# A change to a kernel

A Trainium2 kernel in raw Bass. Each change is traced through the code before it is run; then its result is given, and at the end why.

## The inputs

From the reference program:

~~~python
kernel_name = 'mk_conv_attn_hybrid_d2_conv_nhwc256_r4_748602'
~~~

The reference program's inputs, by name, type and shape:

~~~text
x: float32 [8, 16, 16, 64]
L0_conv_om_kernel: float32 [3, 3, 64, 27]
L0_conv_om_bias: float32 [27]
L0_conv_kernel: float32 [576, 64]
L0_conv_bias: float32 [1, 1, 1, 64]
L1_attn_ln_gamma: float32 [64]
L1_attn_ln_beta: float32 [64]
L1_attn_f_in_proj_w: float32 [256, 64]
L1_attn_f_conv_w: float32 [128, 1, 4]
L1_attn_f_conv_b: float32 [128]
L1_attn_f_x_proj_w: float32 [48, 128]
L1_attn_f_dt_proj_w: float32 [128, 16]
L1_attn_f_dt_proj_b: float32 [128]
L1_attn_f_A_log: float32 [128, 16]
L1_attn_f_D: float32 [128]
L1_attn_f_out_proj_w: float32 [64, 128]
L1_attn_b_in_proj_w: float32 [256, 64]
L1_attn_b_conv_w: float32 [128, 1, 4]
L1_attn_b_conv_b: float32 [128]
L1_attn_b_x_proj_w: float32 [48, 128]
L1_attn_b_dt_proj_w: float32 [128, 16]
L1_attn_b_dt_proj_b: float32 [128]
L1_attn_b_A_log: float32 [128, 16]
L1_attn_b_D: float32 [128]
L1_attn_b_out_proj_w: float32 [64, 128]
L1_ffn_W_gat: float32 [64, 16]
L1_ffn_att_src: float32 [4, 4]
L1_ffn_att_dst: float32 [4, 4]
L1_ffn_b_gat: float32 [16]
L1_ffn_ln_gamma: float32 [16]
L1_ffn_ln_beta: float32 [16]
L1_ffn_W1: float32 [4, 64, 128]
L1_ffn_b1: float32 [4, 128]
L1_ffn_W2: float32 [4, 128, 64]
L1_ffn_b2: float32 [4, 64]
L1_ffn_edge_index: int32 [2, 262144]
~~~

## The kernel

This version passes the check below. Parts that the changes do not touch are left out, as marked.

~~~python
from contextlib import ExitStack
import concourse.bass as bass
from concourse import mybir
P = 128
BATCH, HEIGHT, WIDTH, C = 8, 16, 16, 64
SEQ = HEIGHT * WIDTH
T = BATCH * SEQ
NT = T // P
K2 = 9
OM = 3 * K2
OMW = 32
DI, DS, DTR, TAPS = 128, 16, 16, 4
SEQP = SEQ + 2 * (TAPS - 1)
HALF = T // 2
EDGES = 262144
EPP = EDGES // P
# ... lines 17 to 23 stand in the diff
ROUNDS = CAP // 8
OMQ = 4
TPQ = NT // OMQ
POOL_TAPS = 5
NPO = T // P
# ... lines 29 to 37 left out
LW = 32
BIG = 1.0e30
# ... lines 40 to 46 left out
AX = mybir.AxisListType.X
class Link:
    def __init__(self, eng, sem):
        self.eng, self.sem, self.n = eng, sem, 0
    def __call__(self, ins):
        self.go(ins)
        self.wait()
    def go(self, ins):
        self.n += 1
        ins.then_inc(self.sem, 1)
    def wait(self):
        self.eng.wait_ge(self.sem, self.n)
def program(nc, a, out):
    with ExitStack() as ctx:
# ... lines 61 to 64 left out
        ps = ctx.enter_context(nc.psum_tensor("ps", [P, 8, 512], F32))
# ... lines 66 to 76 left out
        ident = sb("ident", [P, P])
# ... lines 78 to 86 left out
        iota_n = sb("iota_n", [P, P], BF16)
        tri = sb("tri", [P, P], BF16)
        sel = sb("sel", [96, 32], BF16)
        iota_j = sb("iota_j", [P, NPO])
# ... lines 91 to 98 left out
        vec = [sb(f"vec{d}", [P, 3]) for d in range(2)]
# ... lines 100 to 103 left out
        neg_a = [sb(f"neg_a{d}", [P, DS]) for d in range(2)]
        diag_d = [sb(f"diag_d{d}", [P, P]) for d in range(2)]
# ... lines 106 to 123 left out
        keys = sb("keys", [P, EPP + CAP])
        comp = keys[:, EPP:EPP + CAP]
        hi_b = sb("hi_b", [P, EPP], BF16)
# ... lines 127 to 130 left out
        owner_b = sb("owner_b", [P, CAP], BF16)
# ... lines 132 to 135 left out
        base_b = sb("base_b", [P, P], BF16)
        ell = sb("ell", [P, 2, W])
        ell_i = sb("ell_i", [P, 3, W], I32)
        src_idx = sb("src_idx", [P, W], I32)
        jslot = sb("jslot", [P, 2, W])
        pen = sb("pen", [P, NPO, W])
        hist_s = sb("hist_s", [P, LO])
        cnt4 = sb("cnt4", [P, 4, NPO])
        cnt = sb("cnt", [P, NPO])
        nleft = sb("nleft", [P, 2])
        nleft_i = sb("nleft_i", [1, 2], I32)
# ... lines 147 to 168 left out
        ar = Arena("arena", 26800)
        one_hi = ar(HI * HCH, BF16).rearrange("p (v e) -> p v e", v=HI)
        one_lo = ar(LO * HCH, BF16).rearrange("p (v e) -> p v e", v=LO)
        s_buf = [ar(K2 * SEQ).rearrange("p (k y x) -> p k y x", k=K2, x=WIDTH)]
# ... lines 173 to 186 stand in the diff
        x0_at = ar.top
        xs, zs, dtv, uu = ([ar(T)] for _ in range(4))
        bc3 = [ar(T, BF16) for _ in range(2)]
        loop_at = ar.top
# ... lines 191 to 193 left out
        x1_at = ar.top
        for x in (xs, zs, dtv, uu):
            x.append(ar(T))
        ar.top = loop_at
# ... lines 198 to 209 stand in the diff
        hid = [ar(HID * 8) for _ in range(2)]
        assert ar.top <= x0_at + 2 * T
        ar.top = x0_at + 2 * T
        a_e, b_e = (ar(HEADS * NPO * W).rearrange("p (h j w) -> p h j w", h=HEADS, j=NPO) for _ in range(2))
# ... lines 214 to 217 left out
        ar.top = x1_at
# ... lines 219 to 229 left out
        ar.top = x1_at + T
        prod = ar(HE * NPO * WC_MAX)
        ar.top = x1_at + 2 * T
# ... lines 233 to 237 left out
        br = Arena("arena2", 10528)
        xpad = br(BATCH * (HEIGHT + 2) * (WIDTH + 2)).rearrange("p (b y x) -> p b y x", b=BATCH, x=WIDTH + 2)
        xc = br(T, parts=C).rearrange("p (b q) -> p b q", b=BATCH)
        wx = br(NT * K2 * WIDTH).rearrange("p (t k x) -> p t k x", t=NT, k=K2)
        xn2 = wx.rearrange("p t k x -> p (t k x)")[:, 0:NT * 2 * C].rearrange("p (t r c) -> p t r c", t=NT, r=2)
# ... lines 243 to 256 stand in the diff
        nb_t = br(ROW * WC_MAX)
        res_d = nc.dram_tensor("res_scratch", [T, C], F32).ap()
        tab_d = nc.dram_tensor("node_rows", [T, ROW], F32).ap()
        cnt_d = nc.dram_tensor("hist_scratch", [4, T], F32).ap()
        left_d = nc.dram_tensor("left_scratch", [1, P * (ROW + 1)], F32).ap()
        names = """x_in edge_in wconv_in gb_in wmamba_in cw_in wffn_in att_in pool_step xdup_in ident_ready const_ready dve_step act_step
            xt_ready stats_ready pair_ready var_ready std_ready gn_ready xhat_ready xhat2_ready xc_ready
            ompad_ready omt_psum omt_ready om_ready om_read off_ready abs_step wx_ready
            hat_ready s_ready s2_ready st_psum st_ready xk_psum xk_ready conv_out t1_ready
            onehot_ready onehot_used hist_ready hist_out hist_back
            ln_var ln_std res_ready res_out res_back xn_ready xn2_ready xnt_psum xnt_ready taps_ready
# ... lines 268 to 274 stand in the diff
        s = {n: sem(n) for n in names}
        block = ctx.enter_context(nc.Block())
        PRE = ("f_", "b_")
        edge_v = a["edges"].rearrange("r (p e) -> r p e", p=P)
        @block.sync
        def _(sp):
            x_tiles = a["x"].rearrange("(t p) c -> p t c", p=P)
            for r in range(2):
                sp.dma_start(x_dup[:, :, r, :], x_tiles).then_inc(s["xdup_in"], 16)
# ... lines 284 to 287 left out
            sp.dma_start(b_om[:], a["om_bias"].to_broadcast([P, OM])).then_inc(s["wconv_in"], 16)
            sp.dma_start(w_cv[:], a["kernel"].rearrange("(k c) n -> c k n", c=C)).then_inc(s["wconv_in"], 16)
            sp.dma_start(b_cv[:], a["bias"]).then_inc(s["wconv_in"], 16)
            sp.dma_start(src_i, edge_v[0]).then_inc(s["edge_in"], 16)
            sp.dma_start(dst_i, edge_v[1]).then_inc(s["edge_in"], 16)
            sp.dma_start(x_tok[:], x_tiles).then_inc(s["x_in"], 16)
            for d, pre in enumerate(PRE):
                sp.dma_start(cw_b[d], a[pre + "conv_w"].to_broadcast([P, TAPS * DI])
                             .rearrange("p (k c) -> p k c", k=TAPS)).then_inc(s["cw_in"], 16)
                for r in range(2):
                    sp.dma_start(in_w[d][C * r:C * r + C, :], a[pre + "in_w"]).then_inc(s["cw_in"], 16)
            for d, pre in enumerate(PRE):
                sp.dma_start(vec[d][:], a[pre + "vec"]).then_inc(s["wmamba_in"], 16)
                sp.dma_start(xd_w[d][:], a[pre + "xd_w"]).then_inc(s["wmamba_in"], 16)
                for r in range(3):
                    sp.dma_start(xp_w[d][:, 32 * r:32 * r + 32], a[pre + "xp_w"][:, DTR:DTR + 2 * DS]).then_inc(s["wmamba_in"], 16)
                sp.dma_start(dp_w[d][:], a[pre + "dp_w"]).then_inc(s["wmamba_in"], 16)
                sp.dma_start(neg_a[d][:], a[pre + "a_log"]).then_inc(s["wmamba_in"], 16)
                sp.dma_start(o_w[d][:], a[pre + "o_w"]).then_inc(s["wmamba_in"], 16)
# ... lines 307 to 313 left out
            sp.dma_start(b2[:], a["b2"].to_broadcast([96, EXP * C])).then_inc(s["wffn_in"], 16)
            sp.dma_start(att[:].rearrange("p a n -> p (a n)"), a["att"].to_broadcast([P, 2 * HE])).then_inc(s["att_in"], 16)
            sp.dma_start(rows16[:].rearrange("p a n -> p (a n)"), a["rows16"].to_broadcast([P, 3 * HE])).then_inc(s["att_in"], 16)
            for g in range(NT // TPQ):
                sp.wait_ge(s["res_ready"], g + 1)
                sp.dma_start(res_d.rearrange("(t p) c -> p t c", p=P)[:, TPQ * g:TPQ * g + TPQ], x_tok[:, TPQ * g:TPQ * g + TPQ]).then_inc(s["res_out"], 16)
# ... lines 320 to 329 left out
            sp.dma_start(last[:], tab_d[LAST:T, :].to_broadcast([P, ROW])).then_inc(s["last_in"], 16)
# ... lines 331 to 337 left out
        def _(g):
# ... lines 339 to 342 left out
            g.sem_inc(s["ident_ready"], 1)
# ... lines 344 to 367 left out
            for part in range(3):
                k(g.affine_select(out=sel[:], in_=sel[:], compare_op=ALU.not_equal, fill=1.0, base=-32 * part,
                                  pattern=[[-1, 32]], channel_multiplier=1))
# ... lines 371 to 396 stand in the diff
                g.wait_ge(s["dt_ready"], d + 1)
                g.tensor_tensor(uu[d], dtv[d], xs[d], ALU.mult).then_inc(s["uu_ready"], 1)
            g.wait_ge(s["bc_ready"], 2)
            for blk in range(4):
                with g.Fori(0, DS // 2) as it:
                    for e in range(2):
                        n = it * 2 + (16 * blk + e)
                        g.wait_ge(s["scan_ready"], n + 3)
                        g.wait_ge(s["c_ready"], n + 2)
                        g.wait_ge(s["g_used"], n + 1)
                        g.tensor_tensor(gg[e], hh[e], cs[e], ALU.mult).then_inc(s["g_ready"], 1)
            g.sem_inc(s["pause_step"], 1)
            g.wait_ge(s["left_known"], 1)
            rounds = g.value_load(nleft_i[0:1, 0:1], min_val=0, max_val=EPP)
            with g.If(rounds > 0):
                g.wait_ge(s["tab_out"], 16)
                with g.Fori(0, rounds) as r:
                    with g.Fori(0, 8) as c:
# ... lines 415 to 427 left out
                        g.dma_start(left_all.rearrange("p e r -> p (e r)"), left_d.to_broadcast([P, P * (ROW + 1)])).then_inc(s["left_in"], 16)
                        g.wait_ge(s["left_in"], n * 16 + 16)
            g.wait_ge(s["tab_out"], 16)
            g.wait_ge(s["idx_ready"], 1)
            for w in range(W):
                g.indirect_dma_start(out=nb[:, w, :], out_offset=None, in_=tab_d,
                                     in_offset=bass.IndirectOffsetOnAxis(ap=src_idx[:, w:w + 1], axis=0)).then_inc(s[f"nb_in{sum(w >= x for x in W_AT[1:])}"], 16)
# ... lines 435 to 443 left out
        def _(pe):
# ... lines 445 to 450 left out
            pe.wait_ge(s["const_ready"], 1)
# ... lines 452 to 473 left out
            def xk_part(n):
                b, tau, hf = n // 4, (n // 2) % 2, n % 2
                if n >= 1:
                    pe.wait_ge(s["xk_ready"], n)
                pe.matmul(ps[:, 7, 0:288], xc[:, b, P * tau:P * tau + P],
                          w_cv[:].rearrange("p k n -> p (k n)")[:, 288 * hf:288 * hf + 288], start=True, stop=True).then_inc(s["xk_psum"], 1)
            def conv_tail(i):
                b = i // 2
                pe.wait_ge(s["st_ready"], 3 * i + 3)
                pe.wait_ge(s["xk_ready"], 4 * b + 4)
                if i >= 2:
                    pe.wait_ge(s["t1_ready"], i - 1)
# ... lines 486 to 488 left out
                pe.matmul(o, ones_f[:], b_cv[:], start=True, stop=False)
                for t in range(K2):
                    for tau in range(2):
# ... lines 492 to 507 stand in the diff
            for n in range(4):
                xk_part(n)
            for i in range(NT):
                pe.wait_ge(s["s_ready"], i + 1)
                pe.wait_ge(s["s2_ready"], i + 1)
                for q in range(3):
# ... lines 514 to 520 left out
                    m.then_inc(s["st_psum"], 1)
                if i < NT - 2:
                    xk_part(4 + 2 * i)
                if i:
# ... lines 525 to 540 stand in the diff
                m = pe.transpose(ps[:, i // 4, (i % 4) * P:(i % 4) * P + P], xn2[:, i].rearrange("p r c -> p (r c)"), ident[:])
                if i in (NT - TPQ - 1, NT - 1):
                    m.then_inc(s["xnt_psum"], 1)
# ... lines 544 to 549 stand in the diff
                for hf in range(2):
                    if d:
                        pe.wait_ge(s["rest_ready"], hf + 1)
                    for q in (2 * hf, 2 * hf + 1):
                        for j in range(TAPS // 2):
                            shift = 2 * j if d == 0 else TAPS + 1 - 2 * j
                            m = pe.matmul(ps[:, q, :], w_tap[d][:, j, :], xnt[:, 2 * q:2 * q + 2, shift:shift + SEQ],
                                          start=(j == 0), stop=(j == TAPS // 2 - 1))
# ... lines 558 to 563 stand in the diff
                    for q in (2 * hf, 2 * hf + 1):
                        m = pe.matmul(ps[:, 4 + q, :], in_w[d][0:C, DI:2 * DI], xnt[0:C, 2 * q:2 * q + 2, TAPS - 1:TAPS - 1 + SEQ],
                                      start=True, stop=True)
                    m.then_inc(s["z_psum"], 1)
            def project_bc_dt(d):
                for hf in range(2):
                    pe.wait_ge(s["xs_ready"], 2 * d + hf + 1)
                    for q in (2 * hf, 2 * hf + 1):
                        m = pe.matmul(ps[0:96, q, :], xp_w[d][:], xs[d][:, 512 * q:512 * q + 512], start=True, stop=True)
                    m.then_inc(s["dbc_psum"], 1)
                for hf in range(2):
                    if d == 0:
                        pe.wait_ge(s["z_ready"], hf + 1)
                    else:
                        pe.wait_ge(s["sp_abs"], hf + 1)
                        pe.wait_ge(s["sp_relu"], hf + 1)
                    for q in (2 * hf, 2 * hf + 1):
# ... lines 581 to 601 stand in the diff
            def rows(d, hf, i0, n, e):
                pe.wait_ge(s["scan_ready"], n + 1)
                for q in range(2):
                    m = pe.matmul(ps[:, 6 * e + q, :], sel[:, i0].to_broadcast([96, P]),
                                  bc3[d][0:96, hf * HALF + 512 * q:hf * HALF + 512 * q + 512], start=True, stop=True)
                m.then_inc(s["b_psum"], 1)
            def rows_c(d, hf, i0, n):
                pe.wait_ge(s["c_ready"], n + 1)
# ... lines 610 to 612 left out
                m.then_inc(s["c_psum"], 1)
            def add_state(n, e):
                pe.wait_ge(s["g_ready"], n + 3)
                for q in range(2):
                    m = pe.matmul(ps[:, 4 + q, :], ident[:], gg[e][:, 512 * q:512 * q + 512], start=False, stop=True, skip_group_check=True)
                m.then_inc(s["g_used"], 1)
# ... lines 619 to 625 left out
            pe.wait_ge(s["rest_ready"], 4)
            pe.wait_ge(s["diag_ready"], 2)
            first_rows(0)
            for blk in range(4):
# ... lines 630 to 633 left out
                if blk:
                    pe.wait_ge(s["yg_ready"], blk)
# ... lines 636 to 705 left out
        def _(act):
# ... lines 707 to 710 left out
            act.wait_ge(s["const_ready"], 1)
            act.wait_ge(s["gn_ready"], 1)
            for b in range(BATCH):
                f(xpad[C:P, b, 1:1 + HEIGHT, 0:WIDTH], ps[C:P, b // 2, (b % 2) * SEQ:(b % 2) * SEQ + SEQ].rearrange("p (y x) -> p y x", x=WIDTH),
                  ACT.Identity, scale=gnv[C:P, 1, b:b + 1], bias=gnv[C:P, 2, b:b + 1]).then_inc(s["xhat2_ready"], 1)
            act.wait_ge(s["xhat_ready"], BATCH)
            f(xc.rearrange("p b (y x) -> p b y x", x=WIDTH), xpad[0:C, :, 1:1 + HEIGHT, 1:1 + WIDTH], ACT.Copy).then_inc(s["xc_ready"], 1)
            f(pause[:, 3:4], ident[:, 0:1], ACT.Sigmoid)
            act.wait_ge(s["omt_psum"], 1)
            f(om_t, ps[:, 4, :], ACT.Copy).then_inc(s["omt_ready"], 1)
            def hats(q):
                ii = slice(TPQ * q, TPQ * q + TPQ)
                act.wait_ge(s["off_ready"], q + 1)
                f(wx[:, ii], wx[:, ii], ACT.Abs, bias=pl[:]).then_inc(s["abs_step"], 1)
                f(wy[:, ii], wy[:, ii], ACT.Abs, bias=ph[:]).then_inc(s["abs_step"], 1)
                act.wait_ge(s["abs_step"], 2 * q + 1)
                f(wx[:, ii], wx[:, ii], ACT.Relu, scale=-1.0, bias=1.0)
                act.wait_ge(s["abs_step"], 2 * q + 2)
                f(wy[:, ii], wy[:, ii], ACT.Relu, scale=-1.0, bias=1.0)
                f(msk[:, ii], om[:, ii, 2 * K2:OM], ACT.Sigmoid).then_inc(s["hat_ready"], 1)
            def xk_copy(n):
                b, tau, hf = n // 4, (n // 2) % 2, n % 2
                act.wait_ge(s["xk_psum"], n + 1)
                if b >= 2:
                    act.wait_ge(s["conv_out"], 2 * b - 2)
                f(xk[b % 2][:, tau, 288 * hf:288 * hf + 288], ps[:, 7, 0:288], ACT.Copy).then_inc(s["xk_ready"], 1)
            def ln_root(n):
                sl = slice(TPQ * (n // 2), TPQ * (n // 2) + TPQ)
                act.wait_ge(s["ln_var"], n + 1)
                f(lns[:, 4, sl], lns[:, 3, sl], ACT.Sqrt).then_inc(s["ln_std"], 1)
# ... lines 741 to 743 left out
            for i in range(NT):
                if i >= 2:
                    act.wait_ge(s["conv_out"], i - 1)
                for q in range(3):
                    n = 3 * i + q
                    act.wait_ge(s["st_psum"], n + 1)
                    f(s_t[i % 2][:, 6 * q:6 * q + 6, :].rearrange("p n q -> p (n q)"), banks(2 * (n % 2), 2)[:, 0:6 * P], ACT.Copy).then_inc(s["st_ready"], 1)
# ... lines 751 to 760 stand in the diff
            for part in range(2):
                sl = slice(0, NT - TPQ) if part == 0 else slice(NT - TPQ, NT)
                act.wait_ge(s["xn_ready"], 3 + part)
                f(xn2[:, sl, 0, :], x_tok[:, sl], ACT.Copy)
                f(xn2[:, sl, 1, :], x_tok[:, sl], ACT.Copy).then_inc(s["xn2_ready"], 1)
# ... lines 766 to 768 left out
            act.wait_ge(s["da_zero"], 1)
            for part in range(2):
                act.wait_ge(s["xnt_psum"], part + 1)
                bb = slice(0, 6) if part == 0 else slice(6, 8)
                for r in range(2):
                    rr = slice(C * r, C * r + C)
                    f(xnt[rr, bb, TAPS - 1 - r:TAPS - 1 - r + SEQ], ps[rr, 3 * part:3 + part, :].rearrange("p b n -> p (b n)").rearrange("p (b s) -> p b s", s=SEQ),
                      ACT.Identity, scale=gb[rr, 0:1], bias=gb[rr, 1:2]).then_inc(s["xnt_ready"], 1)
# ... lines 777 to 782 stand in the diff
            cols = [slice(HALF * hf, HALF * hf + HALF) for hf in range(2)]
            def silu_z(d):
# ... lines 785 to 787 left out
            for d in range(2):
                for hf in range(2):
                    act.wait_ge(s["xs_psum"], 2 * d + hf + 1)
                    f(xs[d][:, cols[hf]], banks(2 * hf, 2), ACT.Silu, bias=vec[d][:, 0:1]).then_inc(s["xs_ready"], 1)
                if d == 0:
                    silu_z(d)
                for hf in range(2):
                    act.wait_ge(s["dbc_psum"], 2 * d + hf + 1)
                    f(bc3[d][0:96, cols[hf]], banks(2 * hf, 2, 96), ACT.Copy).then_inc(s["hi_ready"], 1)
                if d:
                    act.wait_ge(s["dt_ready"], d)
                for hf in range(2):
                    act.wait_ge(s["dt_psum"], 2 * d + hf + 1)
                    if d == 0:
                        f(dtv[d][:, cols[hf]], banks(4 + 2 * hf, 2), ACT.Relu, bias=vec[d][:, 1:2]).then_inc(s["sp_relu"], 1)
                    f(sp_t[:, cols[hf]], banks(4 + 2 * hf, 2), ACT.Abs, bias=vec[d][:, 1:2]).then_inc(s["sp_abs"], 1)
                act.wait_ge(s["sp_abs"], 2 * d + 2)
                f(sp_t, sp_t, ACT.Exp, scale=-1.0).then_inc(s["sp_exp"], 1)
                act.wait_ge(s["sp_exp"], d + 1)
                f(uu[d], sp_t, ACT.Ln, bias=1.0).then_inc(s["sp_ln"], 1)
# ... lines 808 to 813 stand in the diff
                lo = 1 - d
                for hf in range(2):
                    blk, c0 = 2 * d + hf, hf * HALF
                    src = dtv[d][:, c0:c0 + HALF].rearrange("p (b s) -> p b s", s=SEQ)[:, :, lo:lo + SEQ - 1]
                    with act.Fori(0, DS // 2) as it:
                        for e in range(2):
                            n = it * 2 + (16 * blk + e)
                            act.wait_ge(s["scan_ready"], n + 1)
                            f(da[e].rearrange("p (b s) -> p b s", s=SEQ)[:, :, lo:lo + SEQ - 1], src, ACT.Exp,
                              scale=neg_a[d][:, bass.ds(it * 2 + e, 1)]).then_inc(s["da_ready"], 1)
                            act.wait_ge(s["c_psum"], n + 1)
                            act.wait_ge(s["g_ready"], n + 1)
                            f(cs[e], banks(2, 2), ACT.Copy).then_inc(s["c_ready"], 1)
            f(pause[:, 3:4], ident[:, 0:1], ACT.Sqrt)
            for q in range(2):
                act.wait_ge(s["dt2_psum"], q + 1)
                f(diff_t[:, 512 * q:512 * q + 512], ps[:, 4 + q, :], ACT.Copy).then_inc(s["dt2_ready"], 1)
            act.wait_ge(s["ln_var"], 9)
            f(lns[:, 4, :], lns[:, 3, :], ACT.Sqrt).then_inc(s["ln_std"], 1)
            for q in range(2):
                act.wait_ge(s["vt_psum"], q + 1)
                f(vt[:, 512 * q:512 * q + 512], ps[:, 6 + q, :], ACT.Copy).then_inc(s["vt_ready"], 1)
# ... lines 836 to 843 left out
            def experts_read(h):
                act.wait_ge(s["eo_psum"], EXP * h + EXP)
                for hf in range(2):
                    j0 = 8 * h + 4 * hf
                    f(eo[:, j0:j0 + 4].rearrange("p j e c -> p (j e c)"), banks(4 * hf, 2), ACT.Copy).then_inc(s["eo_read"], 1)
# ... lines 849 to 876 left out
        def _(v):
            k = Link(v, s["dve_step"])
            def bc(ap, axis, n):
                shape = list(ap.unsqueeze(axis).shape)
                shape[axis] = n
                return ap.unsqueeze(axis).to_broadcast(shape)
            tt, ts, stt = v.tensor_tensor, v.tensor_scalar, v.scalar_tensor_tensor
            v.sem_inc(s["c_ready"], 1)
            v.sem_inc(s["g_ready"], 2)
            v.sem_inc(s["g_used"], 2)
            v.sem_inc(s["scan_ready"], 2)
# ... lines 888 to 892 left out
            k.wait()
            for b in range(BATCH):
                k.go(v.bn_aggr(out=mv[:, b, :], in_=st6[:, b, :]))
            k.wait()
# ... lines 897 to 906 left out
            stt(out=gnv[:, 2, :], in0=gnm[:, :, 0], scalar=-1.0, in1=gnv[:, 1, :], op0=ALU.mult, op1=ALU.mult).then_inc(s["gn_ready"], 1)
            v.wait_ge(s["const_ready"], 1)
            for b in range(BATCH):
                ts(xpad[0:C, b, 1:1 + HEIGHT, 1:1 + WIDTH], ps[0:C, b // 2, (b % 2) * SEQ:(b % 2) * SEQ + SEQ].rearrange("p (y x) -> p y x", x=WIDTH),
                   gnm[0:C, b, 0:1], gnv[0:C, 1, b:b + 1], ALU.subtract, ALU.mult).then_inc(s["xhat_ready"], 1)
            k(ts(pi_tmp[:, 0:1], iota_pi[:], 4, None, ALU.arith_shift_right))
            k(ts(pi_tmp[:, 1:2], iota_pi[:], 15, None, ALU.bitwise_and))
            k(v.tensor_copy(ph[:], pi_tmp[:, 0:1]))
# ... lines 915 to 924 stand in the diff
                   b_om[:].unsqueeze(1).unsqueeze(1).to_broadcast([P, TPQ, OMQ, OM]), ALU.add).then_inc(s["om_read"], 1)
            def offsets(q):
                ii = slice(TPQ * q, TPQ * q + TPQ)
                for i2 in range(2):
                    jj = slice(TPQ * q + i2, TPQ * q + TPQ, 2)
                    k.go(tt(wy[:, jj], bc(om[:, jj, 0:2 * K2:2], 3, HEIGHT),
                            bc(iota_y[:, i2, :].rearrange("p (k y) -> p k y", k=K2), 1, TPQ // 2), ALU.add))
                tt(wx[:, ii], bc(om[:, ii, 1:2 * K2:2], 3, WIDTH), bc(iota_x[:], 1, TPQ), ALU.add).then_inc(s["off_ready"], 1)
            def masks(q):
                ii = slice(TPQ * q, TPQ * q + TPQ)
# ... lines 935 to 949 stand in the diff
            def norm(dst, src, diff, sq, st, n, width, out_sem):
                k(v.tensor_reduce(out=st[:, 0, :], in_=src, axis=AX, op=ALU.add))
# ... lines 952 to 959 left out
                if out_sem is None:
# ... lines 961 to 970 left out
            def ln_first(g):
                sl = slice(TPQ * g, TPQ * g + TPQ)
                center(sl, x_tok[:, sl])
            def ln_second(g):
                sl = slice(TPQ * g, TPQ * g + TPQ)
                v.wait_ge(s["ln_std"], 2 * g + 1)
                k(v.reciprocal(lns[:, 5, sl], lns[:, 4, sl]))
                k(tt(un, lnd, bc(lns[:, 5, sl], 2, C), ALU.mult))
                tt(x_tok[:, sl], x_tok[:, sl], un, ALU.add).then_inc(s["res_ready"], 1)
                center(sl, un)
            def ln_end(g):
                sl = slice(TPQ * g, TPQ * g + TPQ)
                v.wait_ge(s["ln_std"], 2 * g + 2)
                k(v.reciprocal(lns[:, 5, sl], lns[:, 4, sl]))
                v.wait_ge(s["res_out"], 16 * g + 16)
# ... lines 986 to 996 stand in the diff
                    else:
                        m = ts(one_lo[:, x - HI, 0:en], lo_b[:, e0:e0 + en], float(x - HI), None, ALU.is_equal)
                    if x < HI + LO - 1:
                        k.go(m)
                    else:
                        m.then_inc(s["onehot_ready"], 1)
            def extract(r):
                k(v.max(out=comp[:, 8 * r:8 * r + 8], in_=keys[:, 0:EPP]))
                k.go(v.match_replace(out=keys[:, 0:EPP], in_to_replace=comp[:, 8 * r:8 * r + 8], in_values=keys[:, 0:EPP], imm_value=0.0))
            def taps(i):
                if i >= 2:
# ... lines 1008 to 1040 stand in the diff
            k(v.tensor_copy(owner[:], int_a[:, 0, :]))
            k(v.tensor_copy(owner_b[:], owner[:]))
            k(ts(int_a[:, 0, :], key_i[:], 4, 127, ALU.arith_shift_right, ALU.bitwise_and))
            k(ts(dig[:, 0, :], int_a[:, 0, :], 1.0, None, ALU.add))
            k(ts(int_a[:, 1, :], key_i[:], 11, 15, ALU.arith_shift_right, ALU.bitwise_and))
            k(ts(int_a[:, 2, :], key_i[:], 15, None, ALU.bitwise_and))
            k(stt(out=dig[:, 1, :], in0=int_a[:, 2, :], scalar=16.0, in1=int_a[:, 1, :], op0=ALU.mult, op1=ALU.add))
# ... lines 1048 to 1068 stand in the diff
                m = v.memset(xnt[rr, :, TAPS - 1 - r + SEQ:SEQP], 0.0)
                if r:
# ... lines 1071 to 1105 stand in the diff
                        v.wait_ge(s["sp_abs"], 2 * d + hf + 1)
                        ts(dtv[d][:, cols], banks(4 + 2 * hf, 2), vec[d][:, 1:2], 0.0, ALU.add, ALU.max).then_inc(s["sp_relu"], 1)
                v.wait_ge(s["sp_exp"], d + 1)
                k(ts(sp_c, sp_t, 1.0, 1.0, ALU.add, ALU.subtract))
                k(tt(sp_c, sp_t, sp_c, ALU.subtract))
                v.wait_ge(s["sp_ln"], d + 1)
                k(tt(sp_c, sp_c, uu[d], ALU.add))
                v.wait_ge(s["sp_relu"], 2 * d + 2)
# ... lines 1114 to 1122 stand in the diff
                v.memset(da[1].rearrange("p (b s) -> p b s", s=SEQ)[:, :, first:first + 1], 0.0).then_inc(s["da_zero"], 1)
            def scan_state(blk, n, e):
                d, c0 = blk // 2, (blk % 2) * HALF
                b = banks(6 * e, 2)
                v.wait_ge(s["b_psum"], n + 1)
                tt(b, uu[d][:, c0:c0 + HALF], b, ALU.mult).then_inc(s["b_made"], 1)
                v.wait_ge(s["da_ready"], n + 1)
                v.wait_ge(s["g_ready"], n + 1)
                v.wait_ge(s["b_made"], n + 1)
# ... lines 1132 to 1134 left out
                v.tensor_tensor_scan(o, x0, x1, 0.0, ALU.mult, ALU.add).then_inc(s["scan_ready"], 1)
            def gated(blk):
                d, c0 = blk // 2, (blk % 2) * HALF
                v.wait_ge(s["g_used"], 16 * blk + 18)
                tt(zs[d][:, c0:c0 + HALF], zs[d][:, c0:c0 + HALF], banks(4, 2), ALU.mult).then_inc(s["yg_ready"], 1)
# ... lines 1140 to 1142 left out
            for blk in range(4):
                if blk == 2:
                    v.wait_ge(s["uu_ready"], 2)
                    v.wait_ge(s["scan_ready"], 34)
# ... lines 1147 to 1159 left out
            tt(b2_part[0:32, :], b2_rest[0:32, :], b2_part[0:32, :], ALU.subtract).then_inc(s["b2_ready"], 1)
# ... lines 1161 to 1165 left out
            for jj in (slice(0, NPO // 2), slice(NPO // 2, NPO)):
                tt(d_tok[:, jj], t2[:, jj], bc(lns[:, 1, jj], 2, C), ALU.subtract).then_inc(s["diff_ready"], 1)
# ... lines 1168 to 1214 left out
            def left_edges(n, c, at):
# ... lines 1216 to 1230 left out
                for q in range(P // LW):
                    e0 = q * LW
# ... lines 1233 to 1363 left out
~~~

## The check

Each version is built for the chip and then run in the instruction-level simulator with its race detector on. The run must end, and the outputs must be finite and agree with the reference within bounds. A version can fail by a data race, a semaphore race, a deadlock, NaN or inf, wrong values, a read of memory that it has not written, or a refusal by the build. The simulator fills memory that was never written with NaN and refuses most reads of bytes that still belong to an earlier tile.

## Change 1, to the kernel above

~~~diff
--- before.py
+++ after.py
@@ -17,7 +17,6 @@
 LAST = T - 1
 HI, LO = 32, 64
 HCH = 296
-HLF = 136
 CHUNKS = [(e, min(HCH, EPP - e)) for e in range(0, EPP, HCH)]
 CAP = 56
 W = 56
@@ -173,14 +172,16 @@
         s_t = [ar(2 * K2 * P).rearrange("p (n q) -> p n q", n=2 * K2) for _ in range(2)]
         xk = [ar(2 * K2 * C).rearrange("p (t n) -> p t n", t=2) for _ in range(2)]
         wy = ar(NT * K2 * HEIGHT).rearrange("p (t k y) -> p t k y", t=NT, k=K2)
+        wy_end = ar.top
         ar.top = 0
         src_i = ar(EPP, I32)
         dst_i = ar(EPP, I32)
         e_tmp = ar(EPP)
         e_tm2 = ar(EPP)
         e_int = ar(EPP, I32)
+        x_dup = ar(NT * 2 * C).rearrange("p (t r c) -> p t r c", t=NT, r=2)
+        ar.top = wy_end
         cw_b = [ar(TAPS * DI).rearrange("p (k c) -> p k c", k=TAPS) for _ in range(2)]
-        x_dup = ar(NT * 2 * C).rearrange("p (t r c) -> p t r c", t=NT, r=2)
         om_t = s_t[1].rearrange("p n q -> p (n q)")[:, 0:TPQ * P]
         ar.top = 0
         xnt = ar(BATCH * SEQP).rearrange("p (b s) -> p b s", b=BATCH)
@@ -198,12 +199,13 @@
         sp_t = ar(T)
         sp_c = ar(T)
         r1 = ar(T, parts=64)
-        ar.top = x0_at
-        ar.top = x1_at
+        ar.top = x0_at + 2 * T
+        pay = ar(CAP * 2 * W, BF16).rearrange("p (c h w) -> p c h w", c=CAP, h=2)
+        ar.top = (HI + LO) * HCH // 2 - CAP * P // 2
         look = ar(CAP * P, BF16).rearrange("p (c q) -> p c q", c=CAP)
-        slot1 = ar(CAP * W, BF16).rearrange("p (c w) -> p c w", c=CAP)
-        pay = ar(CAP * 2 * W, BF16).rearrange("p (c h w) -> p c h w", c=CAP, h=2)
-        key_tmp = look.rearrange("p c q -> p (c q)")[:, 0:EPP + CAP]
+        slot1 = look.rearrange("p c q -> p (c q)")[:, 0:CAP * W].rearrange("p (c w) -> p c w", c=CAP)
+        key_tmp = look.rearrange("p c q -> p (c q)")[:, CAP * W:CAP * W + EPP + CAP]
+        assert ar.top == (HI + LO) * HCH // 2
         ar.top = 0
         vt = ar(T // 2)
         v_tok, d_tok = (ar(NT * C).rearrange("p (t c) -> p t c", t=NT) for _ in range(2))
@@ -243,14 +245,15 @@
         s2_at = br.top
         s_buf.append(br(K2 * SEQ).rearrange("p (k y x) -> p k y x", k=K2, x=WIDTH))
         s_rows = [b.rearrange("p k y x -> p k (y x)") for b in s_buf]
-        br.top = s2_at
+        br.top = 0
         own1 = br(CAP * P, BF16).rearrange("p (c q) -> p c q", c=CAP)
+        own_end = br.top
         br.top = 0
         cs = [br(HALF) for _ in range(2)]
         br.top = 0
         b2_rest = br(EXP * C, parts=64)
         b2_part = br(EXP * C, BF16, parts=96)
-        br.top = 2 * HALF
+        br.top = own_end
         resb = br(NPO * C).rearrange("p (j c) -> p j c", j=NPO)
         nb = br(W * ROW).rearrange("p (w r) -> p w r", w=W)
         t2 = br(NPO * C).rearrange("p (j c) -> p j c", j=NPO)
@@ -268,7 +271,7 @@
             xs_psum xs_ready z_psum z_ready dbc_psum hi_ready rest_ready mid_ready bc_ready dt_psum
             dtw_psum dtw_ready sp_relu sp_abs sp_exp sp_ln dt_ready uu_ready nega_ready diag_ready
             own_ready base_psum base_read pay_ready ell_psum idx_ready left_psum left_count left_known
-            b_psum b_made c_psum da_ready scan_ready c_ready g_ready g_used da_zero yg_ready
+            ell_read b_psum b_made c_psum da_ready scan_ready c_ready g_ready g_used da_zero yg_ready
             b2_ready t2_psum diff_ready dt2_psum dt2_ready v_ready vt_psum vt_ready h_psum h_ready tab_out last_in nb_in0 nb_in1 nb_in2 nb_in3 e_in exp_ready
             hid_psum hid_ready eo_psum eo_read gate_ready
             left_step pause_step left_idx_ready left_row_in left_out left_in left_e left_exp out_ready out2_ready out_done""".split()
@@ -371,26 +374,33 @@
             k(g.memset(tiebreak[:], 1.0))
             g.affine_select(out=tiebreak[:], in_=tiebreak[:], compare_op=ALU.is_gt, fill=0.0, base=0,
                             pattern=[[1, EXP], [-1, EXP]], channel_multiplier=0).then_inc(s["const_ready"], 1)
-            g.wait_ge(s["const_ready"], 1)
-            g.wait_ge(s["cw_in"], 96)
-            for d in range(2):
+            def tap_weights(d):
                 for r in range(2):
                     rr, tap = slice(C * r, C * r + C), (r if d == 0 else 1 - r)
                     g.tensor_tensor(w_tap[d][rr], in_w[d][rr, 0:DI].unsqueeze(1).to_broadcast([C, TAPS // 2, DI]), cw_b[d][rr, tap:TAPS:2, :],
                                     ALU.mult).then_inc(s["taps_ready"], 1)
                     g.wait_ge(s["taps_ready"], 2 * d + r + 1)
-            g.wait_ge(s["wmamba_in"], 2 * 8 * 16)
-            for d in range(2):
-                g.tensor_tensor(diag_d[d][:], ident[:], vec[d][:, 2:3].to_broadcast([P, P]), ALU.mult).then_inc(s["diag_ready"], 1)
-                g.wait_ge(s["diag_ready"], d + 1)
             for i in range(NT):
                 if i % TPQ == 0:
                     g.wait_ge(s["wx_ready"], i // TPQ + 1)
                 if i >= 2:
                     g.wait_ge(s["st_psum"], 3 * i - 3)
+                    if i % 2 == 0:
+                        g.wait_ge(s["s_ready"], i + 1)
                 kk = slice(K2 - POOL_TAPS, K2)
                 g.tensor_tensor(s_buf[i % 2][:, kk], wy[:, i, kk].unsqueeze(3).to_broadcast([P, POOL_TAPS, HEIGHT, WIDTH]),
                                 wx[:, i, kk].unsqueeze(2).to_broadcast([P, POOL_TAPS, HEIGHT, WIDTH]), ALU.mult).then_inc(s["s2_ready"], 1)
+                if i == 3:
+                    g.wait_ge(s["const_ready"], 1)
+                    g.wait_ge(s["cw_in"], 96)
+                    tap_weights(0)
+                elif i == 5:
+                    tap_weights(1)
+                elif i == 7:
+                    g.wait_ge(s["wmamba_in"], 2 * 8 * 16)
+                    for d in range(2):
+                        g.tensor_tensor(diag_d[d][:], ident[:], vec[d][:, 2:3].to_broadcast([P, P]), ALU.mult).then_inc(s["diag_ready"], 1)
+                        g.wait_ge(s["diag_ready"], d + 1)
             for d in range(2):
                 g.wait_ge(s["mid_ready"], d + 1)
                 g.tensor_tensor(bc3[d][0:32, :], r1[0:32, :], bc3[d][0:32, :], ALU.subtract).then_inc(s["bc_ready"], 1)
@@ -492,16 +502,14 @@
                         m = pe.matmul(o, s_t[i % 2][:, 2 * t + tau, :], xk[b % 2][:, tau, C * t:C * t + C],
                                       start=False, stop=(t == K2 - 1 and tau == 1))
                 m.then_inc(s["conv_out"], 1)
-            def hist_chunk(ch, part=None):
+            def hist_chunk(ch):
                 pe.wait_ge(s["onehot_ready"], ch + 1)
-                e0, e1 = (0, CHUNKS[ch][1]) if part is None else (part * HLF, HLF if part == 0 else CHUNKS[ch][1])
-                for e in range(e0, e1, 4):
+                for e in range(0, CHUNKS[ch][1], 4):
                     for q in range(4):
                         m = pe.matmul(ps[32 * q:32 * q + 32, 4, 0:LO], one_hi[:, :, e + q], one_lo[:, :, e + q],
                                       start=(ch == 0 and e == 0), stop=(ch == len(CHUNKS) - 1 and e == CHUNKS[ch][1] - 4),
                                       tile_position=(0, 32 * q))
-                if part != 0:
-                    m.then_inc(s["onehot_used"], 1)
+                m.then_inc(s["onehot_used"], 1)
             om_all()
             om_turn()
             pe.wait_ge(s["xc_ready"], 1)
@@ -525,16 +533,14 @@
                     conv_tail(i - 1)
                 if i < NT - 2:
                     xk_part(5 + 2 * i)
-                if i % 2 == 0 and 1 <= i // 2 < len(CHUNKS):
-                    hist_chunk(i // 2 - 1)
+                if i % 2 and i // 2 < len(CHUNKS):
+                    hist_chunk(i // 2)
+            pe.wait_ge(s["own_ready"], 1)
+            pe.wait_ge(s["xk_ready"], 2 * NT)
+            for c in range(CAP):
+                m = pe.matmul(ps[:, 7, 0:P], tri[:], own1[:, c, :], start=(c == 0), stop=(c == CAP - 1))
+            m.then_inc(s["base_psum"], 1)
             conv_tail(NT - 1)
-            hist_chunk(len(CHUNKS) - 1, 0)
-            pe.wait_ge(s["own_ready"], 1)
-            pe.wait_ge(s["t1_ready"], NT - 1)
-            for c in range(CAP):
-                m = pe.matmul(ps[:, 5, 0:P], tri[:], own1[:, c, :], start=(c == 0), stop=(c == CAP - 1))
-            m.then_inc(s["base_psum"], 1)
-            hist_chunk(len(CHUNKS) - 1, 1)
             for i in range(NT):
                 if i in (0, NT - TPQ):
                     pe.wait_ge(s["xn2_ready"], 1 + (i > 0))
@@ -544,6 +550,7 @@
             pe.wait_ge(s["xnt_ready"], 4)
             pe.wait_ge(s["taps_ready"], 4)
             pe.wait_ge(s["wmamba_in"], 2 * 8 * 16)
+            pe.wait_ge(s["base_read"], 1)
             for d in range(2):
                 pe.matmul(ps[:, 7, DI * d:DI * d + DI], xd_w[d][:], dp_w[d][:], start=True, stop=True).then_inc(s["dtw_psum"], 1)
             def project_x(d):
@@ -558,6 +565,9 @@
                     m.then_inc(s["xs_psum"], 1)
             def project_z(d):
                 for hf in range(2):
+                    if d == 0 and hf:
+                        pe.wait_ge(s["ell_read"], 1)
+                        pe.wait_ge(s["left_known"], 1)
                     if d:
                         pe.wait_ge(s["sp_abs"], 2 + hf + 1)
                         pe.wait_ge(s["sp_relu"], 2 + hf + 1)
@@ -581,21 +591,17 @@
                         m = pe.matmul(ps[:, 4 + q, :], dt_w[d][:], xs[d][:, 512 * q:512 * q + 512], start=True, stop=True)
                     m.then_inc(s["dt_psum"], 1)
             project_x(0)
+            pe.wait_ge(s["pay_ready"], 1)
+            for c in range(CAP):
+                m = pe.matmul(ps[:, 6, 0:2 * W], own1[:, c, :], pay[:, c, :, :].rearrange("p h w -> p (h w)"),
+                              start=(c == 0), stop=(c == CAP - 1))
+            m.then_inc(s["ell_psum"], 1)
+            pe.wait_ge(s["left_count"], 1)
+            pe.transpose(ps[0:1, 6, 256:256 + P], nleft[:, 0:1], ident[:]).then_inc(s["left_psum"], 1)
             pe.wait_ge(s["hist_ready"], 1)
-            pe.wait_ge(s["base_read"], 1)
             pe.wait_ge(s["dtw_ready"], 2)
             project_z(0)
             project_bc_dt(0)
-            pe.wait_ge(s["rest_ready"], 1)
-            pe.wait_ge(s["pay_ready"], 1)
-            for c in range(CAP):
-                m = pe.matmul(ps[:, 0, 0:2 * W], own1[:, c, :], pay[:, c, :, :].rearrange("p h w -> p (h w)"),
-                              start=(c == 0), stop=(c == CAP - 1))
-            m.then_inc(s["ell_psum"], 1)
-            pe.wait_ge(s["left_count"], 1)
-            pe.transpose(ps[0:1, 1, 0:P], nleft[:, 0:1], ident[:]).then_inc(s["left_psum"], 1)
-            pe.wait_ge(s["idx_ready"], 1)
-            pe.wait_ge(s["left_known"], 1)
             project_x(1)
             project_bc_dt(1)
             project_z(1)
@@ -751,10 +757,11 @@
                 if i < NT - 2:
                     xk_copy(4 + 2 * i)
                     xk_copy(5 + 2 * i)
-                if 1 <= i < OMQ:
-                    hats(i)
-                if i >= 6 and i % TPQ in (2, 3):
-                    ln_root(2 * (i // TPQ - 1) + i % 2)
+                if i in (2, 4, 6):
+                    hats(i // 2)
+                if i >= 6 and i % 2 == 0:
+                    ln_root(i // 2 - 3)
+            ln_root(5)
             ln_root(6)
             act.wait_ge(s["s_ready"], NT)
             act.wait_ge(s["s2_ready"], NT)
@@ -777,6 +784,9 @@
             act.wait_ge(s["wmamba_in"], 2 * 8 * 16)
             for d in range(2):
                 f(neg_a[d][:], neg_a[d][:], ACT.Exp).then_inc(s["nega_ready"], 1)
+            for d in range(2):
+                act.wait_ge(s["nega_ready"], d + 1)
+                f(neg_a[d][:], neg_a[d][:], ACT.Copy, scale=-1.0).then_inc(s["nega_ready"], 1)
             for d in range(2):
                 act.wait_ge(s["dtw_psum"], 2)
                 f(dt_w[d][:], ps[:, 7, DI * d:DI * d + DI], ACT.Copy).then_inc(s["dtw_ready"], 1)
@@ -808,6 +818,7 @@
                 act.wait_ge(s["rest_ready"], 2 * d + 2)
                 f(bc3[d][0:64, :], r1, ACT.Copy).then_inc(s["mid_ready"], 1)
             silu_z(1)
+            act.wait_ge(s["nega_ready"], 4)
             for d in range(2):
                 act.wait_ge(s["dt_ready"], d + 1)
                 act.wait_ge(s["da_zero"], 2 + d)
@@ -915,10 +926,8 @@
             k(v.tensor_copy(pl[:], pi_tmp[:, 1:2]))
             k(v.tensor_copy(pf[:], iota_pi[:]))
             v.wait_ge(s["edge_in"], 32)
-            k.go(v.tensor_copy(e_tmp, src_i))
-            k.go(v.tensor_copy(e_tm2, dst_i))
-            k(ts(e_int, dst_i, LO - 1, None, ALU.bitwise_and))
-            k(stt(out=keys[:, 0:EPP], in0=e_tm2, scalar=float(T), in1=e_tmp, op0=ALU.mult, op1=ALU.add))
+            k.go(ts(e_int, dst_i, LO - 1, None, ALU.bitwise_and))
+            k.go(stt(out=keys[:, 0:EPP], in0=dst_i, scalar=float(T), in1=src_i, op0=ALU.mult, op1=ALU.add))
             def read_om():
                 v.wait_ge(s["om_ready"], 1)
                 tt(om[:].rearrange("p (q i) n -> p i q n", q=OMQ), ps[:, 5, :].rearrange("p (i q n) -> p i q n", i=TPQ, q=OMQ)[:, :, :, 0:OM],
@@ -935,15 +944,15 @@
                 v.wait_ge(s["hat_ready"], q + 1)
                 k(ts(msk[:, ii], msk[:, ii], 2.0, None, ALU.mult))
                 tt(wx[:, ii], wx[:, ii], bc(msk[:, ii], 3, WIDTH), ALU.mult).then_inc(s["wx_ready"], 1)
-            k(ts(e_tmp, e_tmp, float(LAST), None, ALU.is_lt))
+            k(ts(e_tmp, src_i, float(LAST), None, ALU.is_lt))
             k(stt(out=lo_b[:], in0=e_tmp, scalar=float(LO), in1=e_int, op0=ALU.mult, op1=ALU.add))
+            k(ts(e_int, dst_i, 6, None, ALU.arith_shift_right))
+            k.go(v.tensor_copy(hi_b[:], e_int))
             read_om()
             v.wait_ge(s["om_read"], 1)
             offsets(0)
-            k(stt(out=e_tm2, in0=e_tm2, scalar=float(T), in1=e_tmp, op0=ALU.is_lt, op1=ALU.mult))
+            k(stt(out=e_tm2, in0=dst_i, scalar=float(T), in1=e_tmp, op0=ALU.is_lt, op1=ALU.mult))
             k(stt(out=keys[:, 0:EPP], in0=keys[:, 0:EPP], scalar=1.0, in1=e_tm2, op0=ALU.add, op1=ALU.mult))
-            k(ts(e_int, dst_i, 6, None, ALU.arith_shift_right))
-            k.go(v.tensor_copy(hi_b[:], e_int))
             def conv_sum(i):
                 v.wait_ge(s["conv_out"], i + 1)
                 tt(x_tok[:, i, :], x_tok[:, i, :], ps[:, 5 + i % 2, 0:C], ALU.add).then_inc(s["t1_ready"], 1)
@@ -986,11 +995,8 @@
                 tt(x_tok[:, sl], lnd, bc(lns[:, 5, sl], 2, C), ALU.mult).then_inc(s["xn_ready"], 1)
             def onehots(ch, part):
                 e0, en = CHUNKS[ch]
-                if part == 0:
-                    if ch:
-                        v.wait_ge(s["onehot_used"], ch)
-                    else:
-                        v.wait_ge(s["taps_ready"], 4)
+                if part == 0 and ch:
+                    v.wait_ge(s["onehot_used"], ch)
                 for x in range(part * (HI + LO) // 2, (part + 1) * (HI + LO) // 2):
                     if x < HI:
                         m = ts(one_hi[:, x, 0:en], hi_b[:, e0:e0 + en], float(x), None, ALU.is_equal)
@@ -1008,33 +1014,33 @@
                     v.wait_ge(s["st_psum"], 3 * i - 3)
                 kk = slice(0, K2 - POOL_TAPS)
                 tt(s_buf[i % 2][:, kk], bc(wy[:, i, kk], 3, WIDTH), bc(wx[:, i, kk], 2, HEIGHT), ALU.mult).then_inc(s["s_ready"], 1)
-            for i in range(NT):
-                if i % TPQ == 0:
-                    masks(i // TPQ)
-                    v.wait_ge(s["wx_ready"], i // TPQ + 1)
-                if i < NT - 1:
-                    taps(i)
-                if i == 0:
-                    v.wait_ge(s["x_in"], 16)
-                if 1 <= i < OMQ:
-                    offsets(i)
-                if i >= 3:
-                    conv_sum(i - 3)
-                if i == NT - 2:
-                    taps(NT - 1)
-                g = i // TPQ - 1
-                if g >= 0 and i % TPQ == 2:
-                    v.wait_ge(s["t1_ready"], TPQ * g + TPQ)
-                    ln_first(g)
-                elif g >= 0 and i % TPQ == 3:
-                    ln_second(g)
-                elif g >= 1 and i % TPQ == 0:
-                    ln_end(g - 1)
-                if i % 2 and i // 2 < ROUNDS:
-                    k.wait()
-                    extract(i // 2)
-                if 1 <= i <= 2 * len(CHUNKS):
-                    onehots((i - 1) // 2, (i - 1) % 2)
+            masks(0)
+            v.wait_ge(s["wx_ready"], 1)
+            taps(0)
+            taps(1)
+            v.wait_ge(s["x_in"], 16)
+            for ch in range(len(CHUNKS)):
+                for part in range(2):
+                    onehots(ch, part)
+                if ch % 2:
+                    masks((ch + 1) // 2)
+                    v.wait_ge(s["wx_ready"], (ch + 1) // 2 + 1)
+                taps(2 * ch + 2)
+                k.wait()
+                extract(ch)
+                taps(2 * ch + 3)
+                if ch + 1 < OMQ:
+                    offsets(ch + 1)
+                if ch:
+                    conv_sum(2 * ch - 1)
+                conv_sum(2 * ch)
+                if ch >= 2 and ch % 2 == 0:
+                    if ch >= 4:
+                        ln_end(ch // 2 - 2)
+                    v.wait_ge(s["t1_ready"], 2 * ch)
+                    ln_first(ch // 2 - 1)
+                elif ch >= 3:
+                    ln_second(ch // 2 - 1)
             k.wait()
             k(ts(key_i[:], comp, -1.0, None, ALU.add))
             k(ts(int_a[:, 0, :], key_i[:], 15, None, ALU.arith_shift_right))
@@ -1048,21 +1054,12 @@
             k(v.memset(same[:, 0:1], 0.0))
             k(tt(same[:, 1:CAP], owner[:, 1:CAP], owner[:, 0:CAP - 1], ALU.is_equal))
             k(v.tensor_tensor_scan(run[:], same[:], same[:], 0.0, ALU.mult, ALU.add))
+            v.wait_ge(s["xk_psum"], 2 * NT)
+            tt(own1, bc(iota_n[:], 1, CAP), bc(owner_b[:], 2, P), ALU.is_equal).then_inc(s["own_ready"], 1)
             conv_sum(NT - 3)
-            conv_sum(NT - 2)
-            ln_end(2)
-            v.wait_ge(s["st_psum"], 3 * NT)
-            tt(own1, bc(iota_n[:], 1, CAP), bc(owner_b[:], 2, P), ALU.is_equal).then_inc(s["own_ready"], 1)
-            conv_sum(NT - 1)
-            v.wait_ge(s["t1_ready"], NT)
-            ln_first(3)
-            ln_second(3)
-            ln_end(3)
-            v.wait_ge(s["base_psum"], 1)
-            k(ts(base_b[:], ps[:, 5, 0:P], float(P), None, ALU.min))
-            v.sem_inc(s["base_read"], 1)
-            k(tt(look, own1, bc(base_b[:], 1, CAP), ALU.mult))
+            ln_second(2)
             v.wait_ge(s["onehot_used"], len(CHUNKS))
+            v.tensor_copy(hist_s[:], ps[:, 4, 0:LO]).then_inc(s["hist_ready"], 1)
             for r in range(2):
                 rr = slice(C * r, C * r + C)
                 k(v.memset(xnt[rr, :, 0:TAPS - 1 - r], 0.0))
@@ -1071,35 +1068,46 @@
                     m.then_inc(s["da_zero"], 1)
                 else:
                     k(m)
+            conv_sum(NT - 2)
+            ln_end(2)
+            v.wait_ge(s["own_ready"], 1)
+            v.wait_ge(s["base_psum"], 1)
+            k(ts(base_b[:], ps[:, 7, 0:P], float(P), None, ALU.min))
+            v.sem_inc(s["base_read"], 1)
+            k(tt(look, own1, bc(base_b[:], 1, CAP), ALU.mult))
+            conv_sum(NT - 1)
+            v.wait_ge(s["t1_ready"], NT)
+            ln_first(3)
+            ln_second(3)
+            ln_end(3)
             k(v.tensor_reduce(out=slot[:], in_=look, axis=AX, op=ALU.add))
-            v.tensor_copy(hist_s[:], ps[:, 4, 0:LO]).then_inc(s["hist_ready"], 1)
             k(tt(slot[:], slot[:], run[:], ALU.add))
             k(tt(slot1, bc(iota_n[:, 0:W], 1, CAP), bc(slot[:], 2, W), ALU.is_equal))
             k(tt(pay[:, :, 0, :], slot1, bc(dig[:, 0, :], 2, W), ALU.mult))
             tt(pay[:, :, 1, :], slot1, bc(dig[:, 1, :], 2, W), ALU.mult).then_inc(s["pay_ready"], 1)
             k(stt(out=comp, in0=slot[:], scalar=float(W) - 0.5, in1=comp, op0=ALU.is_gt, op1=ALU.mult))
             ts(key_tmp, keys[:], 0.5, 0.0, ALU.is_gt, ALU.add, accum_out=nleft[:, 0:1]).then_inc(s["left_count"], 1)
+            v.wait_ge(s["ell_psum"], 1)
+            v.tensor_copy(ell[:].rearrange("p h w -> p (h w)"), ps[:, 6, 0:2 * W]).then_inc(s["ell_read"], 1)
+            v.wait_ge(s["left_psum"], 1)
+            k(v.reduce_max(nleft[0:1, 1:2], ps[0:1, 6, 256:256 + P], AX))
+            k(ts(nleft_i[0:1, 1:2], nleft[0:1, 1:2], 7.0, None, ALU.add))
+            ts(nleft_i[0:1, 0:1], nleft_i[0:1, 1:2], 3, None, ALU.arith_shift_right).then_inc(s["left_known"], 1)
+            v.wait_ge(s["ell_read"], 1)
+            k(v.tensor_copy(ell_i[:, 0, :], ell[:, 1, :]))
+            k(ts(ell_i[:, 1, :], ell_i[:, 0, :], 4, None, ALU.arith_shift_right))
+            k(ts(ell_i[:, 2, :], ell_i[:, 0, :], 15, None, ALU.bitwise_and))
+            k(ts(jslot[:, 1, :], ell[:, 0, :], 1.0, 0.0, ALU.subtract, ALU.max))
+            k(ts(jslot[:, 0, :], ell[:, 0, :], 0.5, -100.0, ALU.is_lt, ALU.mult))
+            k(tt(jslot[:, 0, :], jslot[:, 0, :], ell_i[:, 2, :], ALU.add))
+            stt(out=src_idx[:], in0=jslot[:, 1, :], scalar=16.0, in1=ell_i[:, 1, :], op0=ALU.mult, op1=ALU.add).then_inc(s["idx_ready"], 1)
+            k(tt(pen[:], bc(jslot[:, 0, :], 1, NPO), bc(iota_j[:], 2, W), ALU.is_equal))
+            k(ts(pen[:], pen[:], 1.0, BIG, ALU.subtract, ALU.mult))
             for d in range(2):
                 for hf in range(2):
                     cols = slice(HALF * hf, HALF * hf + HALF)
                     v.wait_ge(s["hi_ready"], 2 * d + hf + 1)
                     tt(r1[:, cols], banks(2 * hf, 2, 64), bc3[d][0:64, cols], ALU.subtract).then_inc(s["rest_ready"], 1)
-                if d == 0:
-                    v.wait_ge(s["left_psum"], 1)
-                    k(v.reduce_max(nleft[0:1, 1:2], ps[0:1, 1, 0:P], AX))
-                    k(ts(nleft_i[0:1, 1:2], nleft[0:1, 1:2], 7.0, None, ALU.add))
-                    ts(nleft_i[0:1, 0:1], nleft_i[0:1, 1:2], 3, None, ALU.arith_shift_right).then_inc(s["left_known"], 1)
-                    v.wait_ge(s["ell_psum"], 1)
-                    k(v.tensor_copy(ell[:].rearrange("p h w -> p (h w)"), ps[:, 0, 0:2 * W]))
-                    k(v.tensor_copy(ell_i[:, 0, :], ell[:, 1, :]))
-                    k(ts(ell_i[:, 1, :], ell_i[:, 0, :], 4, None, ALU.arith_shift_right))
-                    k(ts(ell_i[:, 2, :], ell_i[:, 0, :], 15, None, ALU.bitwise_and))
-                    k(ts(jslot[:, 1, :], ell[:, 0, :], 1.0, 0.0, ALU.subtract, ALU.max))
-                    k(ts(jslot[:, 0, :], ell[:, 0, :], 0.5, -100.0, ALU.is_lt, ALU.mult))
-                    k(tt(jslot[:, 0, :], jslot[:, 0, :], ell_i[:, 2, :], ALU.add))
-                    stt(out=src_idx[:], in0=jslot[:, 1, :], scalar=16.0, in1=ell_i[:, 1, :], op0=ALU.mult, op1=ALU.add).then_inc(s["idx_ready"], 1)
-                    k(tt(pen[:], bc(jslot[:, 0, :], 1, NPO), bc(iota_j[:], 2, W), ALU.is_equal))
-                    k(ts(pen[:], pen[:], 1.0, BIG, ALU.subtract, ALU.mult))
                 if d:
                     for hf in range(2):
                         cols = slice(HALF * hf, HALF * hf + HALF)
@@ -1114,9 +1122,6 @@
                 tt(dtv[d], dtv[d], sp_c, ALU.add).then_inc(s["dt_ready"], 1)
                 if d == 0:
                     v.wait_ge(s["bc_ready"], 1)
-                    v.wait_ge(s["nega_ready"], 2)
-                    for dd in range(2):
-                        k(ts(neg_a[dd][:], neg_a[dd][:], -1.0, None, ALU.mult))
             def no_decay(d):
                 first = 0 if d == 0 else SEQ - 1
                 k(v.memset(da[0].rearrange("p (b s) -> p b s", s=SEQ)[:, :, first:first + 1], 0.0))
~~~

### Trace

1. Hunks in order.
- Constants: `HLF` goes.
- Arena 1: `x_dup` moves below, `cw_b` above `wy`. `pay` goes to `x0_at + 2 * T`; `look`, `slot1` and `key_tmp` share the end of the one-hot area.
- Arena 2: `own1` moves to 0; `resb`, `nb`, `t2`, `nb_t` start at `own_end`.
- Names: `ell_read` is added.
- Pool: tap weights and `diag_d` move into the tap loop, which gains an `s_ready` wait.
- PE: whole hist chunks at odd `i`; base matmul to bank 7; ELL matmuls and count transpose to bank 6, before `project_z(0)`, whose half 1 gains waits.
- ACT: `hats` and `ln_root` rescheduled; `neg_a` negated here.
- DVE: edge keys read int32 directly; the main loop goes by chunk; the tail is reordered.

2. Arena 1 in words. `one_hi` is 0..4736, `one_lo` 4736..14208, `s_buf[0]` to 16512, `s_t` to 21120, `xk` to 23424, `wy` to 25728, `cw_b` to 26752, under 26800. `src_i`, `dst_i`, `e_tmp`, `e_tm2`, `e_int` fill 0..10240 and `x_dup` 10240..12288. The dropped `taps_ready` wait guarded `cw_b`, which no longer lies under the one-hots. The readers of `x_dup` are in omitted lines, though the names `xt_ready` and `stats_ready` place them ahead of GroupNorm, long before the one-hots.

3. Edge keys. `stt(out=keys..., in0=dst_i, scalar=float(T), in1=src_i...)` takes int32 inputs on VectorE, which computes in fp32; 2048·2048 stays below 2^24, so the keys that the `e_tm2` mask keeps are exact. Its `k.go` and that of `e_int` are waited by the following `k(ts(e_tmp...))`. The second `e_int` write follows the waited `lo_b`; `hi_b` is waited by `k(stt(out=e_tm2...))`. Closed.

4. Does the new interleave deadlock? Chunks number 7 (six of 296, one of 272).
- ch 0: `taps(3)` needs `st_psum` 6, PE i=1, whose `s_ready` 2 came from the first two taps. `conv_sum(0)` needs the tail at i=1.
- ch 1: `onehot_used` 1 comes at i=1. `masks(1)` needs `hat_ready` 2, ACT i=2, fed by `offsets(1)` in ch 0. PE i=3's tail 2 needs `t1_ready` 1, done.
- ch 3: `onehot_used` 3 comes at i=5; `ln_second(0)` needs `ln_root(0)` at ACT i=6, fed by `ln_first(0)` in ch 2.
- ch 6: `taps(15)` needs `st_psum` 42, PE i=13; `conv_sum(12)` needs tail 12, which needs `t1_ready` 11, given in ch 5. `ln_end(1)` needs `ln_std` 4 at ACT i=12, fed in ch 5.
- Tail: `own1` waits `xk_psum` 32 (4 + 14·2), reached at i=13. PE then waits `own_ready` before tail 15, which needs `t1_ready` 14 from `conv_sum(13)`; that needs only tail 13. No cycle.

5. Pool's even-`i` wait `s_ready` i+1 is met by `taps(i)`, which does not wait on Pool. Tap weights still end before PE's `taps_ready` 4, with `const_ready` and `cw_in` waited at i=3. Closed.

6. `own1`, arena 2 words 0..3584, covers `xpad` and part of `xc` (2592..4640). `v.wait_ge(s["xk_psum"], 2 * NT)` follows every matmul reading `xc`, and the `om_all()` work precedes those on PE. `cs` at 0..2048 is written after `c_psum`, later on PE than the ELL matmuls. `ROW` and `WC_MAX` are defined in omitted lines, so the arena-2 total cannot be formed.

7. `look` is 10624..14208, `slot1` 10624..12192, `key_tmp` 12192..13244. All are written after `onehot_used` 7. They lie under `bc3` (10288..12336) and `sp_t` (from 12336), if the three unseen lines place `loop_at` as computed from the printed allocations. ACT writes those after `dbc_psum` and `dt_psum`, and PE waits `pay_ready` and `left_count` before that. `pay` at 6192..9328 lies under `dtv[0]` and `uu[0]`, written after `dt_psum`, behind the ELL matmuls. Closed.

8. Bank 7: `pe.wait_ge(s["xk_ready"], 2 * NT)` precedes the base matmuls, and `base_read` precedes the `dtw_psum` matmuls. Bank 4: PE waits `hist_ready` before `project_z(0)`. Closed.

9. `nega_ready`: two Exp increments, then two Copies behind waits of 1 and 2, and the scan waits 4. All increments are on ACT, whose queue the Trainium skill's tensor-engine page calls strict FIFO; count 2 is the second Exp in that order. No fault is pursued.

10. Bank 6, first use. Tail 15 lands in `ps[:, 6]` (5 + 15 % 2) and DVE's `conv_sum(15)` reads it; `v.wait_ge(s["t1_ready"], NT)` precedes `pay_ready`, so the ELL matmuls come after. `project_z(0)` half 1 waits `ell_read` and `left_known`. Both ends are guarded.

11. Between these ends, is the count transpose ordered with the ELL read? PE runs `m.then_inc(s["ell_psum"], 1)`, `pe.wait_ge(s["left_count"], 1)`, then `pe.transpose(ps[0:1, 6, 256:256 + P], ...)`. DVE runs the `key_tmp` instruction with `left_count`, waits `ell_psum`, then `v.tensor_copy(ell..., ps[:, 6, 0:2 * W]).then_inc(s["ell_read"], 1)`. The transpose needs only `left_count`, which DVE raises before the copy. The copy needs only `ell_psum`, which PE raises before the transpose. PE's first `ell_read` wait is in `project_z`, after the transpose; DVE's `left_psum` wait is after the copy.

12. Do they meet? Columns 0..111 and 256..383 are disjoint bytes, but both are in bank 6, and the transpose's partition 0 is in quadrant 0, which the 128-partition copy also reads. The Trainium skill's PSUM page says that a TensorE write and a VectorE read on one bank and quadrant collide even on disjoint columns, and raise an error. The old code put the two results in banks 0 and 1; here they share a bank.

13. Timing favours the overlap. The 56 ELL matmuls can run while DVE does the `comp` update and the 2104-element `key_tmp` pass. The increment of `left_count` then releases the transpose just as DVE goes on to the copy.

14. Remaining places. `ell_read` is waited before `ell` is used; `reduce_max` follows `left_psum`. `rest_ready` for d=0 now follows the ELL work, and PE's removed waits for `idx_ready` and `rest_ready` in that block guarded banks 0 and 1, no longer used there. `neg_a` is final at `nega_ready` 4 before the scans.

15. Ranking: no deadlock or stale read is found on the printed lines; the unknown arena-2 total is a lesser risk. The unordered bank-6 pair exists on every schedule, so the forecast is a data race by PSUM bank conflict between the count transpose and the `ell` copy.

Verdict before the run: it fails with a data race (chance of passing: 13 in 100).

### Result

The version failed with a data race.

~~~text
PsumBankConflict: PSUM bank conflict (core 0): DVE READ(ps) and the earlier PE WRITE(ps) both use PSUM bank 6, partitions 0-31, and nothing orders them: the earlier instruction is PE instruction #2856 and engine DVE is only synchronized with PE instructions through #2855.
Prior Instruction I-3632 :  PE Matmult wait:S[left_count]>=1 out=[dt.float32@ps_set+3328:[[4096, 1], [1, 128]]] in=[dt.float32@ident_set:[[128, 128], [1, 128]], dt.float32@nleft_set:[[2, 128], [1, 1]]] start_tensor_calc=True stop_tensor_calc=True is_transpose=True tile_size=(128, 32) tile_position=(0, 0)  update:S[left_psum]++1
Current Instruction I-5875 : DVE TensorCopy wait:S[ell_psum]>=1 out=[dt.float32@ell_set:[[112, 128], [1, 112]]] in=[dt.float32@ps_set+3072:[[4096, 128], [1, 112]]]  update:S[ell_read]++1
~~~

## Trying a fix

Step 11 found it: I-3632 is the count transpose, PE #2856, in bank 6; I-5875, the `ell` copy, is synchronized only through #2855, the last ELL matmul. DVE must wait for `left_psum` before the copy; that later PE increment orders the transpose without holding PE.

~~~diff
--- before.py
+++ after.py
@@ -1089,6 +1089,6 @@
             ts(key_tmp, keys[:], 0.5, 0.0, ALU.is_gt, ALU.add, accum_out=nleft[:, 0:1]).then_inc(s["left_count"], 1)
             v.wait_ge(s["ell_psum"], 1)
+            v.wait_ge(s["left_psum"], 1)
             v.tensor_copy(ell[:].rearrange("p h w -> p (h w)"), ps[:, 6, 0:2 * W]).then_inc(s["ell_read"], 1)
-            v.wait_ge(s["left_psum"], 1)
             k(v.reduce_max(nleft[0:1, 1:2], ps[0:1, 6, 256:256 + P], AX))
             k(ts(nleft_i[0:1, 1:2], nleft[0:1, 1:2], 7.0, None, ALU.add))
~~~

The copy now starts after #2856 has completed. No cycle arises: the transpose needs `left_count`, which DVE raises earlier, and the next bank 6 write waits for `ell_read` and `left_known`. The moved wait brings no new space or count. The remaining risk is a fault hidden behind this one, in the moved `neg_a` negation, the overlays of `key_tmp` and `pay`, or omitted lines that use the shifted second arena; none is found on the printed lines. Chance of passing: 83 in 100.

The patched version passed the check.

The run confirms that the copy, held until `left_psum`, is ordered after the count transpose, and that no other fault stops the check; the patched version was not run on a chip. The patch cures the fault and keeps both results in bank 6. It gives up letting the `ell` copy start before the transpose. A `pe.wait_ge(s["ell_read"], 1)` before the transpose, in place of the moved wait, would be another mend, not run; with both, PE and DVE would wait for each other.

## Why change 1 failed

The deciding rule is from the Trainium skill's PSUM page: a TensorE write and a VectorE read on one bank and quadrant collide even on disjoint columns. Before the change, banks 0 and 1 kept the two results apart, so neither access needed an order against the other. A chip would be harmed where the accesses overlap: the page gives status 1004 and mostly wrong reads.

The trace in hindsight. The forecast was right. Steps 11 and 12 decided it.

Step 5 says `taps(i)` "does not wait on Pool". For i ≥ 2 it waits `st_psum` 3i−3, which PE gives after `s2_ready` i−1, so it waits on Pool indirectly; that is Pool's earlier trip i−2, hence no cycle.

Step 7 says "if the three unseen lines place `loop_at`"; `loop_at = ar.top` is printed, and 2096 + 8192 + 2048 = 12336.

Step 6 rests on left-out lines for `om_all()`; step 13's timing is a guess, not run.

The patched version keeps the arena 2 layout and the `nega_ready` chain and passes, so it settles those doubts for the simulator. No second fault showed.

To carry over. When a change moves PSUM accesses into one bank, check that any two accesses by different engines that share a 32-partition quadrant of it are ordered, two reads included, even where the columns are disjoint.
